# Completion semaphores of the double-buffered node-tile loads in the fused GNN kernel

A Trainium2 kernel in raw Bass, reviewed for correctness before it was run.

## The reference

~~~python
import numpy as np
import jax
import jax.numpy as jnp
def _softmax(x, axis=-1):
    return jax.nn.softmax(x, axis=axis)
def _gelu(x):
    return jax.nn.gelu(x, approximate=True)
def _silu(x):
    return jax.nn.silu(x)
def _sigmoid(x):
    return jax.nn.sigmoid(x)
def _layernorm(x, axis=-1, eps=1e-05):
    m = jnp.mean(x, axis=axis, keepdims=True)
    v = jnp.var(x, axis=axis, keepdims=True)
    return (x - m) / jnp.sqrt(v + eps)
def _scatter_add(tgt, idx, src, axis=0):
    return tgt.at[idx].add(src)
def _segment_sum(src, seg, n):
    return jax.ops.segment_sum(src, seg, n)
kernel_name = 'mk_gnn_preln_d1_gnn_r8_3d1fe4'
def setup_inputs(seed: int=0):
    np.random.seed(seed)
    _w = jnp.asarray
    def _rec_inputs():
        import jax
        import jax.numpy as jnp
        _gk = jax.random.key(seed)
        x = -0.0002117 + 1 * jax.random.normal(jax.random.fold_in(_gk, 1), (12500, 256), jnp.float32)
        src = jax.random.randint(jax.random.fold_in(_gk, 2), (200000,), 0, 12500, jnp.int32)
        dst = jax.random.randint(jax.random.fold_in(_gk, 3), (200000,), 0, 12500, jnp.int32)
        _o = jnp.argsort(dst, stable=True)
        src = src[_o]
        dst = dst[_o]
        return (x, src, dst)
    x, src, dst = _rec_inputs()
    def _L0_gnn_setup():
        import jax, jax.numpy as jnp
        import numpy as np
        N = 12500
        D = 256
        E = 37500
        BN_EPS = 1e-05
        def _batchnorm(x, gamma, beta):
            mean = jnp.mean(x, axis=0)
            var = jnp.var(x, axis=0)
            return (x - mean) * jax.lax.rsqrt(var + BN_EPS) * gamma + beta
        key = jax.random.key(seed)
        ks = jax.random.split(key, 8)
        h = jax.random.normal(ks[0], (N, D), dtype=jnp.float32)
        edge_index = jax.random.randint(ks[1], (2, E), 0, N, dtype=jnp.int64)
        W1 = jax.random.normal(ks[2], (D, 2 * D), dtype=jnp.float32) / np.sqrt(D)
        b1 = jnp.zeros((2 * D,), dtype=jnp.float32)
        g1 = jnp.ones((2 * D,), dtype=jnp.float32)
        bt1 = jnp.zeros((2 * D,), dtype=jnp.float32)
        W2 = jax.random.normal(ks[3], (2 * D, D), dtype=jnp.float32) / np.sqrt(2 * D)
        b2 = jnp.zeros((D,), dtype=jnp.float32)
        g2 = jnp.ones((D,), dtype=jnp.float32)
        bt2 = jnp.zeros((D,), dtype=jnp.float32)
        eps_gin = jnp.zeros((), dtype=jnp.float32)
        return {'h': h, 'edge_index': edge_index, 'W1': W1, 'b1': b1, 'g1': g1, 'bt1': bt1, 'W2': W2, 'b2': b2, 'g2': g2, 'bt2': bt2, 'eps_gin': eps_gin}
    _L0_gnn_all = _L0_gnn_setup()
    _L0_gnn_in = {k: v for k, v in _L0_gnn_all.items() if k in ('W1', 'b1', 'g1', 'bt1', 'W2', 'b2', 'g2', 'bt2', 'eps_gin')}
    del _L0_gnn_all
    return {'x': x, 'src': src, 'dst': dst, 'L0_gnn_W1': _L0_gnn_in['W1'], 'L0_gnn_b1': _L0_gnn_in['b1'], 'L0_gnn_g1': _L0_gnn_in['g1'], 'L0_gnn_bt1': _L0_gnn_in['bt1'], 'L0_gnn_W2': _L0_gnn_in['W2'], 'L0_gnn_b2': _L0_gnn_in['b2'], 'L0_gnn_g2': _L0_gnn_in['g2'], 'L0_gnn_bt2': _L0_gnn_in['bt2'], 'L0_gnn_eps_gin': _L0_gnn_in['eps_gin']}
def reference(x, src, dst, L0_gnn_W1, L0_gnn_b1, L0_gnn_g1, L0_gnn_bt1, L0_gnn_W2, L0_gnn_b2, L0_gnn_g2, L0_gnn_bt2, L0_gnn_eps_gin):
    import jax
    import jax.numpy as jnp
    def _L0_gnn_ref(h, edge_index, W1, b1, g1, bt1, W2, b2, g2, bt2, eps_gin):
        import jax, jax.numpy as jnp
        import numpy as np
        N = 12500
        D = 256
        E = 37500
        BN_EPS = 1e-05
        def _batchnorm(x, gamma, beta):
            mean = jnp.mean(x, axis=0)
            var = jnp.var(x, axis=0)
            return (x - mean) * jax.lax.rsqrt(var + BN_EPS) * gamma + beta
        src, dst = (edge_index[0], edge_index[1])
        agg = jax.ops.segment_sum(h[src], dst, num_segments=N)
        z = (1.0 + eps_gin) * h + agg
        t = jnp.dot(z, W1) + b1
        t = jax.nn.relu(_batchnorm(t, g1, bt1))
        conv_out = jnp.dot(t, W2) + b2
        out = jax.nn.relu(_batchnorm(conv_out + h, g2, bt2))
        return out
    edge_index = jnp.stack([src, dst])
    h = jnp.maximum(_layernorm(x, axis=-1), 0.0)
    x = x + _L0_gnn_ref(h, edge_index, L0_gnn_W1, L0_gnn_b1, L0_gnn_g1, L0_gnn_bt1, L0_gnn_W2, L0_gnn_b2, L0_gnn_g2, L0_gnn_bt2, L0_gnn_eps_gin)
    return x
_drawn_inputs = setup_inputs
def setup_inputs(seed=0):
    import zlib
    import numpy as np
    out = dict(_drawn_inputs(seed))
    spreads = {'L0_gnn_b1': (0.0, 0.8),
     'L0_gnn_g1': (1.0, 0.2),
     'L0_gnn_bt1': (0.0, 0.302),
     'L0_gnn_b2': (0.0, 0.8),
     'L0_gnn_g2': (1.0, 0.2),
     'L0_gnn_bt2': (0.0, 0.1)}
    factors = {}
    for name, (base, spread) in spreads.items():
        noise = np.random.default_rng([zlib.crc32(name.encode()), seed]).standard_normal(out[name].shape)
        drawn = base * np.exp(spread * noise) if base else spread * noise
        out[name] = jnp.asarray(drawn.astype(out[name].dtype))
    for name, factor in factors.items():
        out[name] = (out[name] * factor).astype(out[name].dtype)
    return out
~~~

## The kernel before

This version failed with a semaphore race:

~~~text
SemaphoreRace: SP (I-73) increments semaphore 149:s_xt from 32 to 48 and is not ordered after DVE (I-6025)'s wait for it >= 32, which can be met by SP (I-71) (incremented it to 32) and also by this update: on hardware the wait may pass after either.
~~~

Parts that the change does not touch are left out, as marked.

~~~python
import concourse.bass as bass
from concourse import mybir
from contextlib import ExitStack
P = 128
D = 256
F = 512
DB, FB = D // P, F // P
GT = 8
PG = 2
SLOTS = GT * PG
RG = 4
W = 96
HALF = (W - 1) / 2
LN_EPS = BN_EPS = 1e-5
BANK = 512
Q = 4
QN = Q * P
XU = 8
XW = Q * D
X_FIRST = 4
X_EARLY = 16
def ceil(a, b):
    return -(-a // b)
def build(nc, x, src, dst, W1, b1, g1, bt1, W2, b2, g2, bt2, eps_gin, out):
    f32, i32 = mybir.dt.float32, mybir.dt.int32
    ALU = mybir.AluOpType
    ACT = mybir.ActivationFunctionType
    X = mybir.AxisListType.X
    N, E = x.shape[0], src.shape[0]
    NI = ceil(E, P * SLOTS)
    NT = ceil(N, P)
    assert NI == NT and NI >= 4 and N % 4 == 0 and NI * PG <= BANK
    LASTN = N - P * (NT - 1)
    NG, NE = NI * PG, NI * SLOTS
    TILES = ceil(E, P)
    assert ceil(TILES, GT) == NG
    EB = ceil(NE, P)
    FULLB = E // (P * P)
    RROWS = E // P - FULLB * P
    REDGE = E % P
    NZ = NT * P + W
    GW = max(w for w in range(1, BANK + 1) if N % w == 0)
    NW = N // GW
    NQF, NQ = N // QN, ceil(N, QN)
    TAILN = N - NQF * QN
    assert NT % Q == 2 and TAILN == P + LASTN
    ctx = ExitStack()
    with ctx:
        def sb(name, shape, dt=f32):
            return ctx.enter_context(nc.sbuf_tensor(name, shape, dt))
        def sem(name):
            return ctx.enter_context(nc.semaphore(name))
        t_dram = nc.dram_tensor("t_T", (NQ, P, FB, QN), f32, kind="Internal").ap()
# ... lines 54 to 56 left out
        WORK = 7 * XW
        ONCE = [n_early, n_w1, n_sel, n_tb, n_zt, D]
        MAIN = [WORK, sum(ONCE), 2 * EB * P + NE, 3 * GT * D]
        U_AT = X_EARLY * XW
        TIN_AT = U_AT + 2 * FB * QN
# ... lines 62 to 64 left out
        arena = sb("arena", [P, max(sum(MAIN), ST2_AT + DB * NQ * 6)])
        work, once, tables, ring = (arena[:, sum(MAIN[:n]):sum(MAIN[:n + 1])] for n in range(4))
        assert WORK >= max(4 * EB * P, 3 * GT * D + 4 * D) and FB * TAILN <= EB * P and n_zt <= EB * P
        u = arena[:, U_AT:TIN_AT].rearrange("p (b f n) -> p b f n", b=2, n=QN)
        tin = arena[:, TIN_AT:ST2_AT].rearrange("p (b f n) -> p b f n", b=2, n=QN)
        st2 = arena[:, ST2_AT:ST2_AT + DB * NQ * 6].rearrange("p (f s) -> p f s", f=DB)
        rows = [a.rearrange("p (k d) -> p k d", d=D) for a in
                (ring[:, 0:GT * D], ring[:, GT * D:2 * GT * D], work[:, 0:GT * D], work[:, GT * D:2 * GT * D])]
        hrow = [a.rearrange("p (k d) -> p k d", d=D) for a in
                (ring[:, 2 * GT * D:3 * GT * D], work[:, 2 * GT * D:3 * GT * D])]
        after_hrow = [work[:, 3 * GT * D + n * D:3 * GT * D + (n + 1) * D] for n in range(4)]
        tab_i = [work[:, n * EB * P:(n + 1) * EB * P].bitcast(i32).rearrange("p (b e) -> p b e", e=P) for n in (0, 1)]
        tab_f = [work[:, (2 + n) * EB * P:(3 + n) * EB * P].rearrange("p (b e) -> p b e", e=P) for n in (0, 1)]
        piece = [once[:, sum(ONCE[:n]):sum(ONCE[:n + 1])] for n in range(len(ONCE))]
        spare = piece[3]
        g_row, g_h = spare[:, 0:D], spare[:, D:2 * D]
        g_sel = spare[:, 2 * D:2 * D + GW]
        g_iota = spare[:, 1024:1024 + GW]
        g_dst = spare[:, 1600:1601]
        g_stat, g_mv, g_nb = spare[:, 1610:1616], spare[:, 1620:1622], spare[:, 1624:1625]
        g_idx = spare[:, 1632:1633].bitcast(i32)
        src_i = tables[:, 0:EB * P].bitcast(i32)
        dst_f = tables[:, EB * P:2 * EB * P]
        rel = tables[:, 2 * EB * P:2 * EB * P + NE]
        rel_g = rel.rearrange("p (g k) -> p g k", k=GT)
        idx = sb("idx", [P, SLOTS], i32)
        base_i = sb("base_i", [1, NG], i32)
        sel = piece[2].rearrange("p (b k w) -> p b k w", b=2, w=W)
        early_ = piece[0]
        first_i = early_[0:SLOTS, 0:P].bitcast(i32)
        first_f = early_[0:SLOTS, P:2 * P]
        row0 = early_[:, 2 * P:3 * P]
        base_f = early_[:, 384:384 + NG]
        sched = early_[:, 384 + NG:384 + 2 * NG].bitcast(i32)
        iota_w = sb("iota_w", [P, W])
        ident = sb("ident", [P, P])
        prm = early_[0:18, 384 + 2 * NG:384 + 2 * NG + P]
        prmT = sb("prmT", [P, 18])
        b1T, g1T, bt1T = prmT[:, 0:4], prmT[:, 4:8], prmT[:, 8:12]
        b2T, g2T, bt2T = prmT[:, 12:14], prmT[:, 14:16], prmT[:, 16:18]
        eps1 = sb("eps1", [P, 1])
        chk = sb("chk", [P, 4])
        flag_f = sb("flag_f", [1, 1])
        flag = sb("flag", [1, 1], i32)
        st = sb("st", [P, 2, GT, 6])
        mv = sb("mv", [P, 2, GT, 2])
        nb = sb("nb", [P, 2, GT])
        xt = (piece[5], after_hrow[2])
        xst = sb("xst", [P, 6])
        xmv = sb("xmv", [P, 2])
        xnb = sb("xnb", [P, 1])
        hx = after_hrow[3]
        zt = [a.rearrange("p (f n) -> p f n", n=QN) for a in (piece[4], tables[:, EB * P:EB * P + n_zt])]
        tb = piece[3].rearrange("p (f n) -> p f n", n=QN)
        tb_last = tables[:, 0:FB * TAILN].rearrange("p (f n) -> p f n", n=TAILN)
        win_sb = [a[0:W, :] for a in after_hrow[0:2]]
        W1s = piece[1].rearrange("p (k n) -> p k n", n=F)
        W2s = sb("W2s", [P, FB, D])
        st1 = piece[0][:, 0:FB * NQ * 6].rearrange("p (f s) -> p f s", f=FB)
        x_tail = aggT[:, :, 0:QN]
        rl = [W2s.rearrange("p f d -> p (f d)").rearrange("p (f n) -> p f n", n=QN),
              sb("rl_odd", [P, DB, QN])]
        mv1 = sb("mv1", [P, FB, 2])
        sc1 = sb("sc1", [P, FB])
        sh1 = sb("sh1", [P, FB])
        tmp1 = sb("tmp1", [P, FB])
        mv2 = sb("mv2", [P, DB, 2])
        sc2 = sb("sc2", [P, DB])
        sh2 = sb("sh2", [P, DB])
        tmp2 = sb("tmp2", [P, DB])
        ps = ctx.enter_context(nc.psum_tensor("ps", [P, 8, BANK], f32))
        win_ps = [ps[0:W, b, 0:D] for b in (0, 1)]
        winT_ps = ps[:, 2, 0:DB * W].rearrange("p (f w) -> p f w", w=W)
        hT_ps, hT_last = (ps[:, b, 0:D].rearrange("p (f n) -> p f n", n=P) for b in (3, 0))
        t_ps = [ps[:, 4 + m, :] for m in range(FB)]
        tr_ps = [[ps[:, 2 + b, :] for b in (0, 1)], [ps[:, 4 + b, :] for b in (0, 1)]]
        misc_ps = ps[:, 6, :]
        prm_ps = ps[:, 7, 0:18]
        flag_ps = ps[0:1, 5, 0:P]
        g_ps = ps[:, 6:8, :]
        c_ps = [[ps[:, 2 * b + f, :] for f in range(DB)] for b in (0, 1)]
        o_ps = [ps[:, 4 + 2 * b:6 + 2 * b, :] for b in (0, 1)]
        s_ident, s_iota, s_pad, s_zero, s_w = (sem(n) for n in ("s_ident", "s_iota", "s_pad", "s_zero", "s_w"))
        s_apart = sem("s_apart")
        s_first, s_firstf, s_firstT = sem("s_first"), sem("s_firstf"), sem("s_firstT")
        s_tab = [sem("s_tab_src"), sem("s_tab_dst")]
        s_prm, s_par = sem("s_prm"), sem("s_par")
        s_tabf, s_tr, s_trc = ([sem(f"{a}_{b}") for b in ("src", "dst")] for a in ("s_tabf", "s_tr", "s_trc"))
        s_base, s_pre, s_flagT, s_flag = sem("s_base"), sem("s_pre"), sem("s_flagT"), sem("s_flag")
        s_gd, s_gi, s_gr, s_gs, s_gh, s_gm, s_gp, s_gv, s_gq, s_gend = (
            sem(n) for n in ("s_gd", "s_gi", "s_gr", "s_gs", "s_gh", "s_gm", "s_gp", "s_gv", "s_gq", "s_gend"))
        s_idx = sem("s_idx")
        s_rows = [sem(f"s_rows{r}") for r in range(RG)]
        s_bn, s_mv, s_sd, s_rstd, s_st, s_h, s_sel, s_agg, s_add = (
            sem(n) for n in ("s_bn", "s_mv", "s_sd", "s_rstd", "s_st", "s_h", "s_sel", "s_agg", "s_add"))
        s_ev, s_wT = sem("s_ev"), sem("s_wT")
        s_xt, s_xbn, s_xmv, s_xsd, s_xrs, s_xst, s_hx, s_hT, s_hTc, s_zt, s_t, s_tb, s_tst, s_td = (
            sem(n) for n in ("s_xt", "s_xbn", "s_xmv", "s_xsd", "s_xrs", "s_xst", "s_hx", "s_hT", "s_hTc", "s_zt",
                             "s_t", "s_tb", "s_tst", "s_td"))
        s_bn1, s_bn2, s_root1, s_root2 = sem("s_bn1"), sem("s_bn2"), sem("s_root1"), sem("s_root2")
        s_tin = [sem(f"s_tin{b}") for b in range(2)]
        s_u, s_c, s_y, s_yst = sem("s_u"), sem("s_c"), sem("s_y"), sem("s_yst")
        s_x = [sem(f"s_x{b}") for b in range(XU)]
        s_o = sem("s_o")
        s_rl, s_oT, s_sum = sem("s_rl"), sem("s_oT"), sem("s_sum")
        NTR = ceil(EB, 4)
        ZP, ZW = NZ // 24, NZ // 32
        ZV = ZP + 12 * ZW
        ZA = [ZV, ZV + NZ // 4, ZV + NZ * 5 // 12, NZ]
        def wait_apart(eng, s, value):
            eng.wait_ge(s, value)
            eng.sem_inc(s_apart, 1)
        def tiles_of(g):
            return min(GT, TILES - g * GT)
        TAB_LOADS = 16 * (bool(FULLB) + bool(RROWS) + bool(REDGE))
        def at_least(i, least):
            return not isinstance(i, int) or i >= least
        def over(eng, first, n, body):
            for i in range(min(first, n)):
                body(i)
            if n > first:
                with eng.Fori(first, n) as i:
                    body(i)
        def chunks(eng, un, n_full, body, tail):
            rounds = n_full // un
            def round_(r):
                for k in range(un):
                    body(r * un + k, k, r)
            if rounds:
                over(eng, 1, rounds, round_)
            for q in range(rounds * un, n_full):
                body(q, q % un, q // un)
            if TAILN:
                tail(n_full, n_full % un, n_full // un)
        def x_place(q, rows_):
            if isinstance(q, int) and q == NQF:
                return x_tail[0:rows_, :, :]
            return arena[0:rows_, bass.ds(q * XW, XW)].rearrange("p (b n) -> p b n", b=2)
        block = ctx.enter_context(nc.Block())
        @block.sync
        def _(sp):
            sp.dma_start(first_i, src[0:SLOTS * P].rearrange("(t e) -> t e", e=P)).then_inc(s_first, 16)
            if FULLB:
                for n, a in ((1, dst), (0, src)):
                    sp.dma_start(tab_i[n][:, 0:FULLB, :], a[0:FULLB * P * P].rearrange("(b p e) -> p b e", p=P, e=P)
                                 ).then_inc(s_tab[n], 16)
            sp.wait_ge(s_pad, 2)
            for n, a in ((1, dst), (0, src)):
                at = FULLB * P * P
                if RROWS:
                    sp.dma_start(tab_i[n][0:RROWS, FULLB, :], a[at:at + RROWS * P].rearrange("(p e) -> p e", e=P)
                                 ).then_inc(s_tab[n], 16)
                if REDGE:
                    at += RROWS * P
                    sp.dma_start(tab_i[n][RROWS:RROWS + 1, FULLB, 0:REDGE], a[at:E].rearrange("(p e) -> p e", p=1)
                                 ).then_inc(s_tab[n], 16)
            r = 0
            for a in (b1, g1, bt1, b2, g2, bt2):
                k = a.shape[0] // P
                sp.dma_start(prm[r:r + k, :], a.rearrange("(r c) -> r c", c=P)).then_inc(s_prm, 16)
                r += k
            sp.dma_start(eps1[:, :], eps_gin.partition_broadcast(P)).then_inc(s_prm, 16)
            sp.dma_start(W1s[:, :, :], W1.rearrange("(k p) n -> p k n", p=P)).then_inc(s_w, 16)
            sp.dma_start(W2s[:, :, :], W2.rearrange("(k p) n -> p k n", p=P)).then_inc(s_w, 16)
            def load_node_tile(c, n=P):
                if c == 1:
                    sp.wait_ge(s_add, 1)
                if c >= 2:
                    sp.wait_ge(s_hx, c - 1)
                sp.dma_start(xt[c % 2][0:n, :], x[bass.ds(c * P, n), :]).then_inc(s_xt, 16)
            def store_t(q):
                sp.wait_ge(s_tb, FB * (q + 1))
                if q < NQF:
                    sp.dma_start(t_dram[q, :, :, :], tb[:, :, :]).then_inc(s_td, 16)
                else:
                    sp.dma_start(t_dram[q, :, :, 0:TAILN], tb_last[:, :, :]).then_inc(s_td, 16)
            def load_x(q, rows_=P):
                k, r = q % XU, q // XU
                if r:
                    sp.wait_ge(s_x[k], 16 * r)
                sp.dma_start(x_place(q, rows_),
                             x[q * QN:q * QN + rows_ * 4, :].rearrange("(p b k) d -> p b (k d)", b=2, k=2)
                             ).then_inc(s_x[k], 16)
            for c in range(NT):
                load_node_tile(c, P if c < NT - 1 else LASTN)
                if c > 2 * Q and c % Q == 1:
                    store_t((c - 2 * Q - 1) // Q)
            def load_t(q, k, r, n=QN):
                if at_least(q, 2):
                    sp.wait_ge(s_u, FB * (q - 1))
                sp.dma_start(tin[:, k % 2, :, 0:n],
                             t_dram[bass.ds(q, 1), :, :, 0:n].rearrange("c p f n -> p (c f) n")
                             ).then_inc(s_tin[k % 2], 16)
            sp.wait_ge(s_add, NG)
            sp.wait_ge(s_td, 16 * (NQF - 1))
            ahead = min(2, NQF - 1)
            for q in range(ahead):
                load_t(q, q, 0)
            for q in range(X_FIRST):
                load_x(q)
            store_t(NQF - 1)
            store_t(NQF)
            sp.wait_ge(s_td, 16 * NQ)
            sp.wait_ge(s_bn1, 5)
            def load_both(q, k, r):
                if at_least(q, ahead):
                    load_t(q, k, r)
                if isinstance(q, int):
                    for m in range(X_FIRST + q, min(X_FIRST + q + 1, X_EARLY, NQF)):
                        load_x(m)
            chunks(sp, 8, NQF, load_both, lambda q, k, r: load_t(q, k, r, TAILN))
            last = [NQ - 1 - (NQ - 1 - b) % 2 for b in (0, 1)]
            at_u, at_tin = U_AT // XW, TIN_AT // XW
            for m, s, v in ((at_tin + 2, s_u, FB * (last[1] + 1)),
                            (at_tin, s_u, FB * (last[0] + 1)),
                            (at_u + 2, s_c, last[1] + 1),
                            (at_u, s_c, last[0] + 1)):
                for q in range(m, min(m + 2, NQF)):
                    sp.wait_ge(s, v)
                    load_x(q)
            if TAILN:
                sp.wait_ge(s_rl, DB)
                load_x(NQF, TAILN // 4)
        @block.gpsimd
        def _(pool):
            nc.gpsimd.memset(tab_i[0][:, EB - 1, :], 0).then_inc(s_pad, 1)
            nc.gpsimd.memset(tab_i[1][:, EB - 1, :], N).then_inc(s_pad, 1)
            nc.gpsimd.memset(ident[:, :], 0.0).then_inc(s_ident, 1)
            pool.wait_ge(s_ident, 1)
            nc.gpsimd.affine_select(out=ident[:, :], in_=ident[:, :], compare_op=ALU.not_equal, fill=1.0, base=0,
                                    pattern=[[-1, P]], channel_multiplier=1).then_inc(s_ident, 1)
            nc.gpsimd.iota(sched, pattern=[[P, NI], [0, PG]], base=-P,
                           channel_multiplier=0).then_inc(s_iota, 1)
            nc.gpsimd.iota(iota_w[:, :], pattern=[[1, W]], base=0, channel_multiplier=0,
                           allow_small_or_imprecise_dtypes=True).then_inc(s_iota, 1)
            nc.gpsimd.memset(aggT[:, :, 0:ZP], 0.0).then_inc(s_zero, 1)
            def gather(g):
                if g == 0:
                    wait_apart(pool, s_idx, 1)
                if g == PG:
                    pool.wait_ge(s_trc[1], NTR)
                    wait_apart(pool, s_trc[0], NTR)
                if g >= RG:
                    wait_apart(pool, s_h, g - RG + 1)
                for k in range(tiles_of(g)):
                    t = g * GT + k
                    at = idx[:, t:t + 1] if g < PG else src_i[:, t:t + 1]
                    nc.gpsimd.indirect_dma_start(
                        out=rows[g % RG][:, k, :], out_offset=None, in_=x[:, :],
                        in_offset=bass.IndirectOffsetOnAxis(ap=at, axis=0)).then_inc(s_rows[g % RG], 16)
            for g in range(RG):
                gather(g)
            pool.wait_ge(s_flag, 1)
            ok = pool.value_load(flag[0:1, 0:1], min_val=0, max_val=1)
            with pool.If(ok < 1):
                nc.gpsimd.iota(g_iota, pattern=[[1, GW]], base=0, channel_multiplier=0,
                               allow_small_or_imprecise_dtypes=True).then_inc(s_iota, 1)
                with pool.Fori(0, TILES) as t:
                    wait_apart(pool, s_gi, t + 1)
                    nc.gpsimd.indirect_dma_start(
                        out=g_row, out_offset=None, in_=x[:, :],
                        in_offset=bass.IndirectOffsetOnAxis(ap=g_idx, axis=0)).then_inc(s_gr, 16)
            for g in range(RG, NG):
                gather(g)
            def store_out(q, k, r, rows_=P):
                pool.wait_ge(s_sum, q + 1)
                nc.gpsimd.dma_start(out[bass.ds(q * QN, rows_ * 4), :].rearrange("(p b k) d -> p b (k d)", b=2, k=2),
                                    x_place(q, rows_)).then_inc(s_o, 16)
            chunks(pool, XU, NQF, store_out, lambda q, k, r: store_out(q, k, r, TAILN // 4))
            pool.wait_ge(s_o, 16 * NQ)
        @block.vector
        def _(dve):
            V = nc.vector
# ... lines 338 to 375 left out
                V.tensor_copy(dst_f[:, 4 * b * P:4 * b * P + w], tr_ps[1][b % 2][:, 0:w]).then_inc(s_trc[1], 1)
            def statistics(g):
                n, v = tiles_of(g), g // RG * GT + tiles_of(g)
                dve.wait_ge(s_rows[g % RG], 16 * v)
                partial_moments([rows[g % RG][:, k, :] for k in range(n)], [st[:, g % 2, k, :] for k in range(n)],
                                s_bn)
            def mean_and_var(g):
                if g >= 2:
                    dve.wait_ge(s_h, g - 1)
                n = tiles_of(g)
                moments([st[:, g % 2, k, :] for k in range(n)], [mv[:, g % 2, k, :] for k in range(n)], s_bn, s_mv,
                        g + 1)
            def one_over(std, s_root, s_inv, v):
                dve.wait_ge(s_root, v)
                V.reciprocal(std, std).then_inc(s_inv, 1)
            def shift_of(mean, std, shift, s_inv, s_done, v):
                dve.wait_ge(s_inv, v)
                V.scalar_tensor_tensor(shift, mean, -1.0, std, ALU.mult, ALU.mult).then_inc(s_done, 1)
            def inverse(g):
                one_over(mv[:, g % 2, :, 1], s_sd, s_rstd, g + 1)
            def shift(g):
                shift_of(mv[:, g % 2, :, 0], mv[:, g % 2, :, 1], nb[:, g % 2, :], s_rstd, s_st, g + 1)
            def selection(g):
                if g >= 2:
                    dve.wait_ge(s_agg, g - 1)
                V.tensor_tensor(sel[:, g % 2, :, :],
                                rel[:, g * GT:(g + 1) * GT].unsqueeze(2).to_broadcast([P, GT, W]),
                                iota_w[:, :].unsqueeze(1).to_broadcast([P, GT, W]), ALU.is_equal).then_inc(s_sel, 1)
            statistics(0)
            mean_and_var(0)
            dve.wait_ge(s_base, 1)
            own(V.tensor_scalar(base_f, misc_ps[:, 0:NG], HALF, None, ALU.add))
            dve.wait_ge(s_iota, 2)
            own(V.tensor_tensor(rel_g, dst_f[:, 0:NE].rearrange("p (g k) -> p g k", k=GT),
                                base_f.unsqueeze(2).to_broadcast([P, NG, GT]), ALU.subtract))
            own(V.tensor_scalar(iota_w[:, :], iota_w[:, :], -HALF, None, ALU.add))
            selection(0)
            own(V.tensor_tensor(base_f, base_f, sched, ALU.subtract))
            own(V.tensor_reduce(chk[:, 0:1], rel, X, ALU.max, apply_absolute_value=True))
            own(V.tensor_reduce(chk[:, 1:2], base_f, X, ALU.min))
            own(V.tensor_scalar(chk[:, 2:3], chk[:, 0:1], -1.0, 2 * HALF, ALU.mult, ALU.add))
            V.tensor_reduce(chk[:, 3:4], chk[:, 1:3], X, ALU.min).then_inc(s_pre, 1)
            statistics(1)
            dve.wait_ge(s_flagT, 2)
            own(V.tensor_reduce(flag_f[:, :], flag_ps, X, ALU.min))
            V.tensor_scalar(flag[:, :], flag_f[:, :], HALF, None, ALU.is_ge).then_inc(s_flag, 1)
            V.tensor_copy(prmT[:, :], prm_ps).then_inc(s_par, 1)
            V.tensor_scalar(eps1[:, :], eps1[:, :], 1.0, None, ALU.add).then_inc(s_par, 1)
            dve.wait_ge(s_par, done[0] + 2)
            V.tensor_copy(base_i[:, :], misc_ps[0:1, 0:NG]).then_inc(s_pre, 1)
            dve.wait_ge(s_flag, 1)
            ok = dve.value_load(flag[0:1, 0:1], min_val=0, max_val=1)
            dve.wait_ge(s_zero, 6)
            dve.wait_ge(s_pre, 2)
            with dve.If(ok < 1):
                dve.wait_ge(s_iota, 3)
                V.memset(g_nb, 0.0).then_inc(s_gd, 1)
                with dve.Fori(0, TILES) as t:
                    own = t * (4 + 2 * NW) + 1
                    dve.wait_ge(s_gd, own)
                    V.tensor_copy(g_idx, src_i[:, bass.ds(t, 1)]).then_inc(s_gi, 1)
                    V.tensor_copy(g_dst, dst_f[:, bass.ds(t, 1)]).then_inc(s_gd, 1)
                    dve.wait_ge(s_gr, 16 * t + 16)
                    V.bn_stats(g_stat, g_row).then_inc(s_gd, 1)
                    wait_apart(dve, s_gd, own + 2)
                    V.bn_aggr(g_mv, g_stat).then_inc(s_gv, 1)
                    dve.wait_ge(s_gq, t + 1)
                    V.reciprocal(g_mv[:, 1:2], g_mv[:, 1:2]).then_inc(s_gd, 1)
                    dve.wait_ge(s_gd, own + 3)
                    V.scalar_tensor_tensor(g_nb, g_mv[:, 0:1], -1.0, g_mv[:, 1:2], ALU.mult, ALU.mult).then_inc(s_gs, 1)
                    dve.wait_ge(s_gh, t + 1)
                    V.memset(g_nb, 0.0).then_inc(s_gd, 1)
                    with dve.Fori(0, NW) as w:
                        n = t * NW + w
                        dve.wait_ge(s_gd, own + 4 + 2 * w)
                        V.tensor_tensor(g_sel, g_iota, g_dst.to_broadcast([P, GW]), ALU.is_equal).then_inc(s_gm, 1)
                        dve.wait_ge(s_gm, n + 1)
                        V.tensor_scalar(g_dst, g_dst, float(-GW), None, ALU.add).then_inc(s_gd, 1)
                        dve.wait_ge(s_gp, n + 1)
                        z = aggT[:, :, bass.ds(w * GW, GW)]
                        V.tensor_tensor(z, z, g_ps[:, :, 0:GW], ALU.add).then_inc(s_gd, 1)
                V.memset(base_i[:, :], NT * P).then_inc(s_gend, 1)
                dve.wait_ge(s_gend, 1)
                dve.wait_ge(s_gd, TILES * (4 + 2 * NW) + 1)
            def add_window(w):
                at = dve.value_load(base_i[0:1, w:w + 1], min_val=0, max_val=NT * P)
                dve.wait_ge(s_wT, w + 1)
                if w >= 1:
                    dve.wait_ge(s_add, w)
                z = aggT[:, :, bass.ds(at, W)]
                V.tensor_tensor(z, z, winT_ps, ALU.add).then_inc(s_add, 1)
            def rows_of_node_tile(c):
                return P if c < NT - 1 else LASTN
            def statistics_node_tile(c):
                n = rows_of_node_tile(c)
                dve.wait_ge(s_xt, 16 * c + 16)
                partial_moments([xt[c % 2][0:n, :]], [xst[0:n, :]], s_xbn)
            def mean_and_var_node_tile(c):
                n = rows_of_node_tile(c)
                if c >= 1:
                    dve.wait_ge(s_hx, c)
                moments([xst[0:n, :]], [xmv[0:n, :]], s_xbn, s_xmv, c + 1)
            def inverse_node_tile(c):
                n = rows_of_node_tile(c)
                one_over(xmv[0:n, 1:2], s_xsd, s_xrs, c + 1)
            def shift_node_tile(c):
                n = rows_of_node_tile(c)
                shift_of(xmv[0:n, 0:1], xmv[0:n, 1:2], xnb[0:n, :], s_xrs, s_xst, c + 1)
            def z_tile(c):
                n, q, at = rows_of_node_tile(c), c // Q, c % Q * P
                dve.wait_ge(s_hT, c + 1)
                dve.wait_ge(s_add, min(PG * (c + 2), NG))
                if q >= 2 and c % Q == 0:
                    dve.wait_ge(s_t, FB * (q - 1))
                hT = hT_ps if c < NT - 1 else hT_last
                V.scalar_tensor_tensor(zt[q % 2][:, :, at:at + n], hT[:, :, 0:n], eps1[:, 0:1],
                                       aggT[:, :, c * P:c * P + n], ALU.mult, ALU.add).then_inc(s_zt, 1)
            def t_stats(q, m):
                dve.wait_ge(s_tb, FB * q + m + 1)
                t = tb if q < NQF else tb_last
                V.bn_stats(st1[:, m, q * 6:q * 6 + 6], t[:, m, :]).then_inc(s_tst, 1)
            def step(g):
                if 2 <= g < NG:
                    statistics(g)
                if g % 2 == 0:
                    statistics_node_tile(g // 2 - 1)
                if g >= 3:
                    add_window(g - 3)
                inverse(g - 1)
                if g % 2 == 1 and g >= 3:
                    inverse_node_tile((g - 3) // 2)
                if g < NG:
                    selection(g)
                shift(g - 1)
                if g % 2 == 1 and g >= 3:
                    shift_node_tile((g - 3) // 2)
                if g < NG:
                    mean_and_var(g)
                if g % 2 == 0:
                    mean_and_var_node_tile(g // 2 - 1)
                    if g >= 6:
                        z_tile((g - 6) // 2)
                q, m = divmod(g - 2 * PG * Q + 1, PG * Q)
                if q >= 0 and m < FB:
                    t_stats(q, m)
            for g in range(1, NG + 1):
                step(g)
            inverse_node_tile(NT - 1)
            shift_node_tile(NT - 1)
            add_window(NG - 2)
            add_window(NG - 1)
            z_tile(NT - 2)
            z_tile(NT - 1)
            for q in (NQF - 1, NQF):
                for m in range(FB):
                    t_stats(q, m)
            def batch_norm(stats_, mean_var, gT, btT, scale, shift, tmp, blocks, s_own, s_root, s_stats, v):
                dve.wait_ge(s_stats, v)
                for f in range(blocks):
                    last = V.bn_aggr(mean_var[:, f, :], stats_[:, f, :])
                last.then_inc(s_own, 1)
                dve.wait_ge(s_root, 1)
                V.reciprocal(tmp[:, :], tmp[:, :]).then_inc(s_own, 1)
                dve.wait_ge(s_own, 2)
                V.tensor_tensor(scale[:, :], tmp[:, :], gT, ALU.mult).then_inc(s_own, 1)
                dve.wait_ge(s_own, 3)
                V.tensor_tensor(tmp[:, :], mean_var[:, :, 0], scale[:, :], ALU.mult).then_inc(s_own, 1)
                dve.wait_ge(s_own, 4)
                V.tensor_tensor(shift[:, :], btT, tmp[:, :], ALU.subtract).then_inc(s_own, 1)
            batch_norm(st1, mv1, g1T, bt1T, sc1, sh1, tmp1, FB, s_bn1, s_root1, s_tst, FB * NQ)
            def y_chunk(q, k, r, n=QN):
                dve.wait_ge(s_c, q + 1)
                for f in range(DB):
                    y = aggT[:, f, bass.ds(q * QN, n)]
                    last = V.scalar_tensor_tensor(y, c_ps[k % 2][f][:, 0:n], b2T[:, f:f + 1], y, ALU.add, ALU.add)
                last.then_inc(s_y, 1)
                dve.wait_ge(s_y, q + 1)
                for f in range(DB):
                    last = V.bn_stats(st2[:, f, bass.ds(q * 6, 6)], aggT[:, f, bass.ds(q * QN, n)])
                last.then_inc(s_yst, 1)
            chunks(dve, 4, NQF, y_chunk, lambda q, k, r: y_chunk(q, k, r, TAILN))
            batch_norm(st2, mv2, g2T, bt2T, sc2, sh2, tmp2, DB, s_bn2, s_root2, s_yst, NQ)
            def residual(q, k, r, rows_=P):
                dve.wait_ge(s_x[k], 16 * r + 16)
                dve.wait_ge(s_oT, q + 1)
                V.tensor_tensor(x_place(q, rows_), o_ps[k % 2][0:rows_, :, :],
                                x_place(q, rows_), ALU.add).then_inc(s_sum, 1)
            chunks(dve, XU, NQF, residual, lambda q, k, r: residual(q, k, r, TAILN // 4))
        @block.scalar
        def _(act):
            S = nc.scalar
# ... lines 567 to 583 left out
            def root_node_tile(c):
                n = rows_of_node_tile(c)
                act.wait_ge(s_xmv, c + 1)
                S.activation(xmv[0:n, 1:2], xmv[0:n, 1:2], ACT.Sqrt, bias=LN_EPS).then_inc(s_xsd, 1)
            def normalise(g):
                act.wait_ge(s_st, g + 1)
# ... lines 590 to 595 left out
            def norm_node_tile(c):
                n = rows_of_node_tile(c)
                act.wait_ge(s_xst, c + 1)
                if c >= 1:
                    act.wait_ge(s_hT, c)
                S.activation(hx[0:n, :], xt[c % 2][0:n, :], ACT.Relu, bias=xnb[0:n, :], scale=xmv[0:n, 1:2]
                             ).then_inc(s_hx, 1)
            def keep_hT(c):
                n = rows_of_node_tile(c)
                act.wait_ge(s_zt, c + 1)
                hT = hT_ps if c < NT - 1 else hT_last
                S.copy(aggT[:, :, c * P:c * P + n], hT[:, :, 0:n]).then_inc(s_hTc, 1)
            def keep_window(w):
                act.wait_ge(s_agg, w + 1)
# ... lines 610 to 612 left out
            def t_and_b1(q, m):
                act.wait_ge(s_t, FB * q + m + 1)
                if 1 <= q < NQF:
                    if m == 0:
                        act.wait_ge(s_td, 16 * q)
                    act.wait_ge(s_tst, FB * (q - 1) + m + 1)
                t, n = (tb, QN) if q < NQF else (tb_last, TAILN)
                S.activation(t[:, m, :], t_ps[m][:, 0:n], ACT.Identity, bias=b1T[:, m:m + 1], scale=1.0
                             ).then_inc(s_tb, 1)
            root(0)
            zero_step(2)
# ... lines 624 to 673 left out
            def relu2(q, k, r, n=QN):
                if at_least(q, 2):
                    act.wait_ge(s_oT, q - 1)
                for f in range(DB):
                    S.activation(rl[k % 2][:, f, 0:n], aggT[:, f, bass.ds(q * QN, n)], ACT.Relu,
                                 bias=sh2[:, f:f + 1], scale=sc2[:, f:f + 1]).then_inc(s_rl, 1)
            chunks(act, XU, NQF, relu2, lambda q, k, r: relu2(q, k, r, TAILN))
        @block.tensor
        def _(pe):
            T = nc.tensor
# ... lines 684 to 718 left out
            def transpose_h(c):
                n = P if c < NT - 1 else LASTN
                pe.wait_ge(s_hx, c + 1)
                if 1 <= c < NT - 1:
                    pe.wait_ge(s_hTc, c)
                hT = hT_ps if c < NT - 1 else hT_last
                for f in range(DB):
                    last = T.transpose(hT[:, f, 0:n], hx[0:n, f * P:(f + 1) * P], ident[0:n, 0:n])
                last.then_inc(s_hT, 1)
            def times_W1(q, m):
                if m == 0:
                    pe.wait_ge(s_zt, min(Q * (q + 1), NT))
                if q >= 1:
                    pe.wait_ge(s_tb, FB * (q - 1) + m + 1)
                n = QN if q < NQF else TAILN
                for k in range(DB):
                    last = T.matmul(t_ps[m][:, 0:n], W1s[:, k, m * P:(m + 1) * P], zt[q % 2][:, k, 0:n],
                                    start=k == 0, stop=k == DB - 1)
                last.then_inc(s_t, 1)
            pe.wait_ge(s_prm, 16 * 7)
            T.transpose(prm_ps, prm[:, :], ident[0:18, 0:18]).then_inc(s_flagT, 1)
# ... lines 740 to 799 left out
_INS = ["x", "src", "dst", "L0_gnn_W1", "L0_gnn_b1", "L0_gnn_g1", "L0_gnn_bt1", "L0_gnn_W2", "L0_gnn_b2",
        "L0_gnn_g2", "L0_gnn_bt2", "L0_gnn_eps_gin"]
def kernel(**inputs):
# ... lines 803 to 807 left out
    for name in _INS:
# ... lines 809 to 812 left out
        args.append(nc.dram_tensor(f"in_{name}", a.shape, mybir.dt.from_np(a.dtype), kind="ExternalInput").ap())
    out = nc.dram_tensor("out", inputs["x"].shape, mybir.dt.float32, kind="ExternalOutput").ap()
# ... lines 815 to 818 left out
~~~

## The change

Node tiles of `x` are streamed by SP into two alternating buffers while DVE and ACT normalise them. Both buffers used to report to one counting semaphore, so two loads in flight could satisfy each other's waits. The change gives the even and the odd buffer a semaphore each, and DVE waits on the one that belongs to its tile. Reuse of a buffer is still gated by `s_hx`.

~~~diff
--- before.py
+++ after.py
@@ -156,11 +156,12 @@
         s_idx = sem("s_idx")
         s_rows = [sem(f"s_rows{r}") for r in range(RG)]
         s_bn, s_mv, s_sd, s_rstd, s_st, s_h, s_sel, s_agg, s_add = (
             sem(n) for n in ("s_bn", "s_mv", "s_sd", "s_rstd", "s_st", "s_h", "s_sel", "s_agg", "s_add"))
+        s_xt = [sem("s_xt_even"), sem("s_xt_odd")]
         s_ev, s_wT = sem("s_ev"), sem("s_wT")
-        s_xt, s_xbn, s_xmv, s_xsd, s_xrs, s_xst, s_hx, s_hT, s_hTc, s_zt, s_t, s_tb, s_tst, s_td = (
-            sem(n) for n in ("s_xt", "s_xbn", "s_xmv", "s_xsd", "s_xrs", "s_xst", "s_hx", "s_hT", "s_hTc", "s_zt",
+        s_xbn, s_xmv, s_xsd, s_xrs, s_xst, s_hx, s_hT, s_hTc, s_zt, s_t, s_tb, s_tst, s_td = (
+            sem(n) for n in ("s_xbn", "s_xmv", "s_xsd", "s_xrs", "s_xst", "s_hx", "s_hT", "s_hTc", "s_zt",
                              "s_t", "s_tb", "s_tst", "s_td"))
         s_bn1, s_bn2, s_root1, s_root2 = sem("s_bn1"), sem("s_bn2"), sem("s_root1"), sem("s_root2")
         s_tin = [sem(f"s_tin{b}") for b in range(2)]
         s_u, s_c, s_y, s_yst = sem("s_u"), sem("s_c"), sem("s_y"), sem("s_yst")
@@ -230,9 +231,9 @@
                 if c == 1:
                     sp.wait_ge(s_add, 1)
                 if c >= 2:
                     sp.wait_ge(s_hx, c - 1)
-                sp.dma_start(xt[c % 2][0:n, :], x[bass.ds(c * P, n), :]).then_inc(s_xt, 16)
+                sp.dma_start(xt[c % 2][0:n, :], x[bass.ds(c * P, n), :]).then_inc(s_xt[c % 2], 16)
             def store_t(q):
                 sp.wait_ge(s_tb, FB * (q + 1))
                 if q < NQF:
                     sp.dma_start(t_dram[q, :, :, :], tb[:, :, :]).then_inc(s_td, 16)
@@ -467,9 +468,9 @@
             def rows_of_node_tile(c):
                 return P if c < NT - 1 else LASTN
             def statistics_node_tile(c):
                 n = rows_of_node_tile(c)
-                dve.wait_ge(s_xt, 16 * c + 16)
+                dve.wait_ge(s_xt[c % 2], 16 * (c // 2) + 16)
                 partial_moments([xt[c % 2][0:n, :]], [xst[0:n, :]], s_xbn)
             def mean_and_var_node_tile(c):
                 n = rows_of_node_tile(c)
                 if c >= 1:
~~~

## The check

The check is the build for the chip, then a run in the instruction-level simulator with its race detector on. The run must end, and the outputs must be finite and agree with the reference within bounds. The ways it can end:

A. it passes
B. a data race: two accesses to the same memory (SBUF, PSUM or DRAM) that nothing orders, a PSUM bank conflict among them
C. a semaphore race: a wait that different increments can meet, or an increment or clear that is not ordered with a wait and can change what the wait sees
D. deadlock or hang: instructions wait on each other for ever, whether the build finds the cycle, the simulator stops, or the run times out
E. NaN or inf turns up in an output or on the way
F. wrong values: finite, but they differ from the reference by more than the check allows
G. a read of memory that was never written or still holds another tile's data, or an access out of bounds
H. the build refuses the kernel: no space, an operand or instruction that the hardware rules do not allow, or a check of the builder such as low-precision accumulation
I. the chip stops the program with an error

## The review, before the run

Sizes: N=12500, E=200000, NT=NI=98, LASTN=84, NG=196, EB=13, NQF=24, NQ=25, TAILN=212.

**The changed semaphores.** Load c increments `s_xt[c % 2]`, and DVE waits for `16 * (c // 2) + 16`. Even tiles 0..96 and odd tiles 1..97 give 49 loads each. The last waits are 16·48+16 = 784 on both, which matches.

Load c≥2 waits `s_hx >= c - 1`, so tile c-2 is normalised. ACT's norm of c-2 follows `s_xst`, which follows DVE's wait on the same semaphore for c-2. Each increment is therefore ordered after the previous wait on its semaphore, and the reported race is closed. The same chain protects the bytes of `xt[c % 2]`, since both the `bn_stats` and the ACT read are done. No other visible code uses `s_xt`. One more semaphore fits in the 256 on the core, of which some are reserved.

**SP progress in the node phase.** `store_t(q)` sits after load c=4q+9. It needs `s_tb` at 4(q+1), which DVE itself needs by step 8q+18. The next load, tile 4q+10, is needed at step 8q+22, so there is no cycle. The loop issues stores 0..22, and 23 and 24 follow. `s_td` reaches 16·25 as waited.

**Other DMA semaphores.**
- `s_rows[r]`: gather g≥4 waits `s_h` for group g-4, so its increments follow DVE's wait. Safe.
- `s_tin[b]`: `load_t(q)` waits `s_u` for chunk q-2. Safe.
- `s_o`: one wait at the full total. Safe.
- `s_x[k]`: SP waits for 16·r itself before the next load on k, so the increments are ordered with each other. DVE's later wait for 16 can see 32, which should be harmless.

**Arena reuse.** `tin` (20480..24576) lies in the old ring and is loaded after `s_add >= NG`. `x` places 4 and up are loaded after `s_bn1 >= 5` and `s_td >= 16 * NQ`. Places 16..23 wait for the last use of `u` or `tin`. The `x_tail` load waits `s_rl >= DB`. All safe.

**Which `x` chunks are loaded.** This deserves the least trust. `load_x` must run for q=0..24.
- `for q in range(X_FIRST)` issues 0..3.
- `load_both` issues `range(X_FIRST + q, min(X_FIRST + q + 1, X_EARLY, NQF))`, which is one chunk per q, and only under `isinstance(q, int)`.
- `chunks(sp, 8, NQF, ...)` makes 3 rounds of 8. `over(eng, 1, rounds, round_)` runs only round 0 with Python integers; rounds 1 and 2 are a `Fori` with a runtime index. So q is an int for 0..7 only, and m covers 4..11.
- The closing loop starts at `at_tin + 2`=22, `at_tin`=20, `at_u + 2`=18 and `at_u`=16, two chunks each, so it issues 22, 23, 20, 21, 18, 19, 16, 17. The tail issues 24.

Chunks 12, 13, 14 and 15 are never issued. Reaching `X_EARLY` = 16 at one per trip needs integer q up to 11.

The consequence in counts: the first closing load is q=22, with k=6 and r=2, so `sp.wait_ge(s_x[k], 16 * r)` asks `s_x[6] >= 32`. Only q=6 has incremented it, to 16, and q=14 does not exist. SP stops there for ever.

DVE's `residual` passes q=0..11, then waits `s_x[4] >= 32` for q=12, where only q=4 has arrived. Pool waits on `s_sum` behind it.

GpSimd's program is fully visible and has no such load. `load_x` is local to the SP function. Only an `x` load in the omitted ACT lines could fill the gap, and the bound `X_EARLY` in `load_both` suggests SP was meant to do it. The earlier version stopped at node tile 2, long before this phase, so that run says nothing about it.

**Numerics and shapes.** The change touches no values. The 84-row last tile keeps its `n` slices.

Chances: A 11%, B 5%, C 10%, D 67%, E 1%, F 2%, G 2%, H 1%, I 1%.
Forecast: D.

## The result

The version deadlocked.

~~~text
DeadlockException: Deadlock detected!
simulate(): machine quiescent with 5 timeline(s) still parked — deadlock:
  core 0 I-15888: parked on SemWait { wait: SyncWait { sync_type: semaphore, id: 178, ant_name: Some("s_x4"), wait_mode: sem_ge_reg, wait_value: None, wait_reg: Some("DVE_tmp_15838") }, receive_overhead_ns: 11 }
  core 0 I-24394: parked on SemWait { wait: SyncWait { sync_type: semaphore, id: 185, ant_name: Some("s_sum"), wait_mode: sem_ge_reg, wait_value: None, wait_reg: Some("Pool_tmp_5672") }, receive_overhead_ns: 8 }
  core 0 I-24830: parked on SemWait { wait: SyncWait { sync_type: semaphore, id: 184, ant_name: Some("s_oT"), wait_mode: sem_ge_reg, wait_value: None, wait_reg: Some("Activation_tmp_20018") }, receive_overhead_ns: 4 }
  core 0 I-24861: parked on SemWait { wait: SyncWait { sync_type: semaphore, id: 185, ant_name: Some("s_sum"), wait_mode: sem_ge_reg, wait_value: None, wait_reg: Some("PE_tmp_24293") }, receive_overhead_ns: 12 }
  core 0 I-441: parked on SemWait { wait: SyncWait { sync_type: semaphore, id: 180, ant_name: Some("s_x6"), wait_mode: sem_ge_imm, wait_value: Some(32), wait_reg: None }, receive_overhead_ns: 0 }
  Core 0: SP waits for an instruction of its own.
  The program has branches, so an instruction said to be still to come may never run.
  Core 0: SP is stuck at I-441 (DMACopy, kernel.py:246): s_x6 (Sem180) is 16 and must be >= 32. SP I-441 (DMACopy, kernel.py:246) would add 16, but SP is stuck at it.
  Core 0: ACT is stuck at I-24830 (FusedRegOps, just before kernel.py:679): s_oT (Sem184) is 14 and must be >= 15. PE I-24215 (Matmult, kernel.py:797) adds 1 on each pass of its loop, and PE is stuck in that loop at I-24861; 8 more instructions would add to it.
  Core 0: PL is stuck at I-24394 (FusedRegOps, just before kernel.py:332): s_sum (Sem185) is 12 and must be >= 13. DVE I-15846 (TensorTensor, kernel.py:562) adds 1 on each pass of its loop, and DVE is stuck in that loop at I-15888; 8 more instructions would add to it.
  Core 0: DVE is stuck at I-15888 (RegisterAlu, just before kernel.py:562): s_x4 (Sem178) is 16 and must be >= 32. SP I-447 (DMACopy, kernel.py:246) would add 16, but comes 4 instructions after I-441, where SP is stuck.
  Core 0: PE is stuck at I-24861 (FusedRegOps, just before kernel.py:797): s_sum (Sem185) is 12 and must be >= 13. DVE I-15846 (TensorTensor, kernel.py:562) adds 1 on each pass of its loop, and DVE is stuck in that loop at I-15888; 8 more instructions would add to it.
~~~

## The repair

A later version passed the same check. Against the failing version:

~~~diff
--- before.py
+++ after.py
@@ -261,25 +261,24 @@
             ahead = min(2, NQF - 1)
             for q in range(ahead):
                 load_t(q, q, 0)
             for q in range(X_FIRST):
                 load_x(q)
             store_t(NQF - 1)
             store_t(NQF)
             sp.wait_ge(s_td, 16 * NQ)
             sp.wait_ge(s_bn1, 5)
-            def load_both(q, k, r):
-                if at_least(q, ahead):
-                    load_t(q, k, r)
-                if isinstance(q, int):
-                    for m in range(X_FIRST + q, min(X_FIRST + q + 1, X_EARLY, NQF)):
-                        load_x(m)
-            chunks(sp, 8, NQF, load_both, lambda q, k, r: load_t(q, k, r, TAILN))
+            for q in range(NQF):
+                if q >= ahead:
+                    load_t(q, q, 0)
+                if X_FIRST + q < min(X_EARLY, NQF):
+                    load_x(X_FIRST + q)
+            load_t(NQF, NQF, 0, TAILN)
             last = [NQ - 1 - (NQ - 1 - b) % 2 for b in (0, 1)]
             at_u, at_tin = U_AT // XW, TIN_AT // XW
             for m, s, v in ((at_tin + 2, s_u, FB * (last[1] + 1)),
                             (at_tin, s_u, FB * (last[0] + 1)),
                             (at_u + 2, s_c, last[1] + 1),
                             (at_u, s_c, last[0] + 1)):
                 for q in range(m, min(m + 2, NQF)):
                     sp.wait_ge(s, v)
                     load_x(q)
~~~

## Why

The fault lies outside the changed lines, in SP's loads of `x` for the residual phase. `load_x` must run for chunks 0 to 24. `for q in range(X_FIRST)` issues 0 to 3. `load_both` issues one chunk a trip, `range(X_FIRST + q, min(X_FIRST + q + 1, X_EARLY, NQF))`, and only under `if isinstance(q, int)`.

`chunks(sp, 8, NQF, load_both, ...)` makes 24 // 8 = 3 rounds. `over(eng, 1, rounds, round_)` runs round 0 in Python and rounds 1 and 2 in `eng.Fori(first, n)`. There `q = r * un + k` is a runtime value, so the test is false. The integer trips are q = 0 to 7, and they issue chunks 4 to 11.

The closing loop issues, in order, 22, 23, 20, 21, 18, 19, 16, 17, and the tail issues 24. That makes 21 loads of 25. Chunks 12, 13, 14 and 15 are never issued.

**SP.** The first closing load is chunk 22, with k = 22 % 8 = 6 and r = 2. Its `sp.wait_ge(s_x[k], 16 * r)` needs 32. Chunks 6, 14 and 22 are the ones that use `s_x[6]`. Chunk 6 gave 16, chunk 14 is not in the program, and chunk 22's own increment comes after its wait. Hence "s_x6 (Sem180) is 16 and must be >= 32. SP I-441 (DMACopy, kernel.py:246) would add 16, but SP is stuck at it."

**DVE.** In `residual`, chunk 12 (k = 4, r = 1) waits for `s_x[4]` to reach 32, and only chunk 4 has arrived. The next increment in SP's code is chunk 20's load, two loads after chunk 22's. The tool names I-447 for it. So DVE waits for SP, and SP waits for an increment that only the load held by that wait would make.

**The others.** Twelve residuals are done, so `s_sum` is 12. Pool's `store_out` for chunk 12 needs 13, and so does PE. `s_oT` stands at 14, so ACT's `relu2` for chunk 16, which needs `s_oT` at 15, waits for PE. PE's lines are not printed; its part comes from the tool text. These engines are consequences.

**The repair.** The cure is `for q in range(NQF):` in Python together with `if X_FIRST + q < min(X_EARLY, NQF): load_x(X_FIRST + q)`. Now q is always an integer, and q = 0 to 11 issue chunks 4 to 15. Chunks 12 to 15 wait for 16 on `s_x[4]` to `s_x[7]`, which chunks 4 to 7 supply. They bring those semaphores to 32, so chunk 22's wait and DVE's wait can be met. The missing data is loaded, so this is a cure and not a silencing of the check.

The `load_t` lines change form only. `q >= ahead` tests the same thing, and `k % 2` equals `q % 2` as before. The tail chunk, 24, still uses buffer 0.

The split of `s_xt` in the change under review has nothing to do with the deadlock. It removed the race reported before: this run got past the node tiles, and the repair leaves the split alone. The older version has the same `load_both`, but its run ended at the race report.

**Not settled.** Unrolling the `load_t` calls may not have been needed. Two chunks a trip inside `load_both`, `range(X_FIRST + 2 * q, min(X_FIRST + 2 * q + 2, X_EARLY, NQF))`, would also cover 4 to 15 within q = 0 to 5 (not run).

## On a chip

It would hang on a chip too, because SP's wait needs an increment that no instruction able to run would make. This rests on the code's counts and on the Trainium skill's page "Debugging Trainium Hangs", which lists unsatisfiable semaphore waits as a cause of hangs and describes the execute timeout that follows; no chip run is shown.

## The review in hindsight

The review was right and named the fault. The step that decided it was to list which chunks `load_x` really issues, and to notice that `isinstance(q, int)` holds only for the one round that `over` runs in Python: "So q is an int for 0..7 only, and m covers 4..11."

From there the semaphore counts followed. It predicted SP at `s_x[6] >= 32` with 16 present, and DVE at `s_x[4] >= 32` for chunk 12 with Pool behind it. The tool text shows all three. It also kept the old race report from vouching for later code, by noting that the earlier run had stopped long before this phase.

Its open point about the missing chunks was an `x` load in the ACT lines left out. For `s_x4` and `s_x6` the tool names only SP loads as increments to come.

Its remark that DVE's wait for 16 on `s_x[k]` may see 32 is closed by the later version, which passed with `load_x` unchanged.

## What to carry to other kernels

When a body runs partly in Python and partly under a runtime loop, list the trips in which an `isinstance(q, int)` branch is really emitted, and add up everything issued there against what the consumers need. For each semaphore, write down the index of every increment beside the value each wait asks for; a gap in the indices can leave a wait that is never met, or one that a later load's increment meets in place of the missing one. A run that stopped at an early race report gives no evidence of how the phases after that point behave, so review those as if they had never run.
